# Two-layer graph attention with degree-sorted neighbour gathers and a dense fallback

A Trainium2 kernel in Tile, and a series of changes to it. Each change is traced through the code, then its result is given.

The setup loads 16 adjacency blocks through the sync queue into the 16 `ring` slots, numbers the edges on VectorE, counts degrees on ScalarE and stores the numbered rows to `edges`. It then ranks nodes by degree and scatters each node's id and degree into `meta_d`, from which `order`, `degs` and `orderR` are loaded. The fast path walks units of 128 sorted nodes: GpSimd gathers neighbour rows from `xg` or `qg` into ring tiles, VectorE and ScalarE form the softmax, and TensorE sums the weighted rows with 64x64 identity matmuls into one PSUM bank per row half. A unit with more than 24 slots is split into two parts, which `shares` merges. Tile derives the semaphores from tile accesses, generators driven by `tick` set the order in which work is emitted, and a second, dense path is built beside the fast one.

## The inputs

The reference program's inputs, by name, type and shape:

~~~text
x: float32 [8, 2048, 256]
adj: int32 [2048, 2048]
L0_gnn_W1: float32 [256, 256]
L0_gnn_W2: float32 [256, 256]
L0_gnn_W3: float32 [256, 256]
L1_gnn_W: float32 [256, 256]
L1_gnn_a: float32 [128]
~~~

## The kernel

This version passes the check below. Parts that the changes do not touch are left out, as marked.

~~~python
from collections import deque
from contextlib import ExitStack
import concourse.bass as bass
import concourse.tile as tile
from concourse import mybir
from concourse.bass import ts
from concourse.masks import make_identity
from concourse._compat import with_exitstack
F32 = mybir.dt.float32
BF16 = mybir.dt.bfloat16
I32 = mybir.dt.int32
I16 = mybir.dt.int16
I8 = mybir.dt.int8
AF = mybir.ActivationFunctionType
ALU = mybir.AluOpType
AX = mybir.AxisListType
PSUM = bass.MemoryType.PSUM
AT = bass.IndirectOffsetOnAxis
P = 128
ALPHA = 0.2
EPS = 1e-5
H = 4
D = 64
MASKED = -127.0
DOWN = 2.0**-60
UP = 2.0**60
LOWEST = -3.0e38
SLOTS = (38, 24, 23, 21, 20, 19, 19, 18, 17, 17, 16, 15, 15, 14, 13, 12)
CHUNK = 2
RING = 16
LEAD = 5
FAR = float(2**16)
class Weights:
    def __init__(self, nc, const, tmp, ps_tile, w1, w2, w3, wq, a, C, tag):
        KC = C // P
        self.ident = const.tile([P, P], F32, tag="ident", name=f"{tag}ident")
        make_identity(nc, self.ident)
        self.mhalf = const.tile([P, 1], F32, tag="mhalf", name=f"{tag}mhalf")
        nc.gpsimd.memset(self.mhalf, -0.5)
        self.w3 = const.tile([P, KC, C], F32, tag="w3", name=f"{tag}w3_sb")
        self.wqs = const.tile([P, KC, C + 2 * H], F32, tag="wqs", name=f"{tag}wqs")
        self.A = const.tile([P, KC, C], F32, tag="A", name=f"{tag}A")
        a_bc = const.tile([P, 2 * D], F32, tag="a_bc", name=f"{tag}a_bc")
        w12 = tmp.tile([P, 2, KC, C], F32, tag="t", name=f"{tag}w12")
        for t, src in ((w12[:, 0], w1), (w12[:, 1], w2), (self.w3, w3)):
            nc.scalar.dma_start(t, src.rearrange("(k p) d -> p k d", p=P))
        nc.scalar.dma_start(self.wqs[:, :, :C], wq.rearrange("(k p) d -> p k d", p=P))
        nc.scalar.dma_start(a_bc, a.rearrange("(o d) -> o d", o=1).to_broadcast([P, 2 * D]))
        self.given = w12, a_bc
        self.of = nc, tmp, ps_tile, C, tag
    def products(self):
        nc, tmp, ps_tile, C, tag = self.of
        w12, a_bc = self.given
        KC = C // P
        wT = tmp.tile([P, 2, KC, C], F32, tag="t", name=f"{tag}wT")
        for i in range(2):
            pt = ps_tile(f"{tag}ps_w{i}")
            ptv = pt[:, : KC * C].rearrange("p (k d) -> p k d", k=KC)
            for kd in range(KC):
                for kc in range(KC):
                    nc.tensor.transpose(
                        ptv[:, kd, ts(kc, P)], w12[:, i, kc, ts(kd, P)], self.ident
                    )
            nc.vector.tensor_copy(wT[:, i], ptv)
        pa = ps_tile(f"{tag}ps_A")
        for kc in range(KC):
            for kd in range(KC):
                nc.tensor.matmul(
                    pa[:, ts(kc, C)],
                    lhsT=wT[:, 0, kd, ts(kc, P)],
                    rhs=wT[:, 1, kd, :],
                    start=(kd == 0),
                    stop=(kd == KC - 1),
                )
        nc.vector.tensor_copy(self.A, pa[:, : KC * C].rearrange("p (k d) -> p k d", k=KC))
        for k in range(KC):
            for j in range(2):
                prod = tmp.tile([P, H, D], F32, tag="t", name=f"{tag}wa_{k}_{j}")
                nc.vector.tensor_tensor(
                    prod,
                    self.wqs[:, k, :C].rearrange("p (h d) -> p h d", h=H),
                    a_bc[:, ts(j, D)].unsqueeze(1).to_broadcast([P, H, D]),
                    ALU.mult,
                )
                nc.vector.tensor_reduce(
                    self.wqs[:, k, C + (1 - j) * H : C + (2 - j) * H], prod, AX.X, ALU.add
                )
    def rows_of(self, nc, const, j, C):
        self.wd = const.tile([P, C // P, P], F32, tag="wd", name="wd")
        nc.gpsimd.memset(self.wd, 0.0)
        for k in range(C // P):
            nc.vector.tensor_copy(
                self.wd[:, k, :].rearrange("p (h r) -> p h r", h=H)[:, :, 0],
                self.wqs[:, k, C + (1 - j) * H : C + (2 - j) * H],
            )
@with_exitstack
def fast_path(
    ctx: ExitStack,
# ... lines 99 to 108 left out
):
    nc = tc.nc
    B, N, C = x.shape
    NT = N // P
    KC = C // P
    HB = B // 2
    HC = HB * C
    HG = HB * H
    HW = HC // 2
    CD = C + H
    QW = 2 * CD
    offs = [sum(SLOTS[:t]) for t in range(NT)]
    total = sum(SLOTS)
    const = ctx.enter_context(tc.tile_pool(name="const", bufs=1))
    ring = ctx.enter_context(tc.tile_pool(name="ring", bufs=RING))
    xop = ctx.enter_context(tc.tile_pool(name="xown", bufs=2))
    xrp = ctx.enter_context(tc.tile_pool(name="xres", bufs=3))
    gp = ctx.enter_context(tc.tile_pool(name="g", bufs=2))
    wp = ctx.enter_context(tc.tile_pool(name="wide", bufs=4))
    qp = ctx.enter_context(tc.tile_pool(name="q", bufs=1))
    hsp = ctx.enter_context(tc.tile_pool(name="hs", bufs=2))
    ep = ctx.enter_context(tc.tile_pool(name="e", bufs=3))
    sp = ctx.enter_context(tc.tile_pool(name="small", bufs=4))
    ps = ctx.enter_context(tc.tile_pool(name="ps", bufs=4, space=PSUM))
    psa = ctx.enter_context(tc.tile_pool(name="psa", bufs=4, space=PSUM))
    def ps_tile(name):
        return ps.tile([P, 512], F32, tag="ps", name=name)
    def acc_tile(name):
        return psa.tile([P, 512], F32, tag="acc", name=name)
    def ring_tile(name):
        return ring.tile([P, CHUNK * 2 * QW], F32, tag="ring", name=name)
    def wide_tile(name):
        return wp.tile([P, 2 * QW], F32, tag="t", name=name)
    def gather(dst, table, index):
        nc.gpsimd.indirect_dma_start(
            out=dst, out_offset=None, in_=table, in_offset=AT(ap=index, axis=0),
            bounds_check=table.shape[0] - 1, oob_is_err=False,
        )
    def scatter(group, table, index, src):
        nc.gpsimd.engine_nop()
        ins = nc.gpsimd.indirect_dma_start(
            out=table, out_offset=AT(ap=index, axis=0), in_=src, in_offset=None
        )
        tc.declare_no_dep(ins.ins, group=group, reason="no row is written twice")
        tc.add_to_no_dep_group(group, ins.ins)
    xg = [tc.dram_tile([N, HC], F32, name=f"xg_{h}") for h in range(2)]
    edges = tc.dram_tile([N, N], F32, name="edges")
    x1s = [tc.dram_tile([N, HC], F32, name=f"x1s_{h}") for h in range(2)]
    qg = [tc.dram_tile([N, 2 * QW], F32, name=f"qg_{h}") for h in range(2)]
    own_d = [tc.dram_tile([N, HG], F32, name=f"own_{h}") for h in range(2)]
    meta_d = tc.dram_tile([N, 64], I32, name="meta_d")
    setup = tc.manual_schedule()
    setup.__enter__()
    w = Weights(nc, const, wp, ps_tile, w1, w2, w3, wq, a, C, "")
    ident = w.ident
    adjs = []
    for it in range(NT):
        r = ring_tile(f"adj_{it}")
        nc.sync.dma_start(r[:, :N].bitcast(I32), adj[ts(it, P), :])
        adjs.append(r)
    count = xrp.tile([P, N], I16, tag="xr", name="count")
    nc.gpsimd.iota(count, pattern=[[1, N]], base=1, channel_multiplier=0)
    ids = const.tile([P, NT], F32, tag="ids", name="ids")
    nc.gpsimd.iota(
        ids, pattern=[[P, NT]], base=0, channel_multiplier=1, allow_small_or_imprecise_dtypes=True
    )
    meta = hsp.tile([P, NT, 64], I32, tag="hs", name="meta")
    nc.gpsimd.memset(meta, 0)
    cap = const.tile([P, NT], F32, tag="cap", name="cap")
    for t in range(NT):
        nc.gpsimd.memset(cap[:, t : t + 1], float(SLOTS[t]))
        nc.gpsimd.memset(adjs[t][:, N:], 0.0)
    ones = const.tile([P, P], F32, tag="ones", name="ones")
    nc.gpsimd.memset(ones, 1.0)
    deg = const.tile([P, NT], F32, tag="deg", name="deg")
    junk = hsp.tile([P, N], BF16, tag="hs", name="junk")
    def numbered(v):
        nc.vector.scalar_tensor_tensor(v, v.bitcast(I32), 0.0, count, ALU.is_gt, ALU.mult)
    for it in range(NT):
        v = adjs[it][:, :N]
        numbered(v)
        nc.scalar.activation(junk, v, AF.Sign, accum_out=deg[:, it : it + 1])
        nc.sync.dma_start(edges[ts(it, P), :], v)
        if it == 2:
            for b in range(HB):
                nc.sync.dma_start(xg[0][:, ts(b, C)], x[b])
    key = const.tile([P, NT], F32, tag="key", name="key")
    nc.vector.scalar_tensor_tensor(key, deg, float(N), ids, ALU.mult, ALU.subtract)
    nkey = const.tile([P, NT], F32, tag="nkey", name="nkey")
    nc.vector.tensor_scalar_mul(nkey, key, -1.0)
    spread = ring_tile("spread")[:, :N]
    keys = ring_tile("keys")[:, :N]
    for c in range(NT // 4):
        nc.vector.tensor_tensor(
            spread[:, ts(c, 512)].rearrange("p (t n) -> p t n", t=4),
            ident.unsqueeze(1).to_broadcast([P, 4, P]),
            key[:, ts(c, 4)].unsqueeze(2).to_broadcast([P, 4, P]),
            ALU.mult,
        )
        pk = ps_tile(f"ps_key_{c}")
        nc.tensor.matmul(pk, lhsT=ones, rhs=spread[:, ts(c, 512)], start=True, stop=True)
        nc.scalar.copy(keys[:, ts(c, 512)], pk)
    rank = const.tile([P, NT], F32, tag="rank", name="rank")
    ranki = const.tile([P, NT], I32, tag="ranki", name="ranki")
    sign = const.tile([P, NT // 2], F32, tag="sign", name="sign")
    nc.vector.tensor_copy(meta[:, :, 0], ids)
    nc.vector.tensor_copy(meta[:, :, 1], deg)
    junk1 = ring_tile("junk1")[:, :N]
    for it in range(NT):
        if it % 2 == 0:
            nc.vector.tensor_scalar(
                junk1, keys, key[:, it : it + 1], 0.0, ALU.is_gt, ALU.add,
                accum_out=rank[:, it : it + 1],
            )
            continue
        i = it // 2
        nc.scalar.activation(
            junk, keys, AF.Sign, bias=nkey[:, it : it + 1], accum_out=sign[:, i : i + 1]
        )
        nc.vector.tensor_scalar(
            rank[:, it : it + 1], sign[:, i : i + 1], 0.5, 0.5 * (N - 1), ALU.mult, ALU.add
        )
        nc.vector.tensor_copy(ranki[:, it - 1 : it + 1], rank[:, it - 1 : it + 1])
        for j in (it - 1, it):
            scatter("meta", meta_d[:, :], ranki[:, j : j + 1], meta[:, j, :])
    w.products()
    metas = wp.tile([P, NT, 64], I32, tag="t", name="metas")
    nc.scalar.dma_start(metas, meta_d.rearrange("(t p) n -> p t n", p=P))
    order = const.tile([P, NT], I32, tag="order", name="order")
    nc.vector.tensor_copy(order, metas[:, :, 0])
    degs = const.tile([P, NT], F32, tag="degs", name="degs")
    nc.vector.tensor_copy(degs, metas[:, :, 1])
    orderR = const.tile([P, NT, 2], I32, tag="orderR", name="orderR")
    orderP = const.tile([P, NT, 2], I32, tag="orderP", name="orderP")
    half = const.tile([P, NT, 2], F32, tag="half", name="half")
    oidx = const.tile([P, 2, 2, NT, 2], I32, tag="oidx", name="oidx")
    idx = const.tile([P, total], I32, tag="idx", name="idx")
    neg = const.tile([P, total], F32, tag="neg", name="neg")
    nc.vector.tensor_scalar(
        half.rearrange("p t r -> p (t r)"),
        ids[:, 0:1].to_broadcast([P, 2 * NT]), 63.5, None, ALU.is_gt,
    )
    meta_r = meta_d.rearrange("(t r p) n -> p t r n", r=2, p=64)
    for c in range(2):
        nc.scalar.dma_start(orderR[64 * c : 64 * c + 64], meta_r[:, :, :, 0])
    nc.vector.scalar_tensor_tensor(orderP, orderR, 2.0, half, ALU.mult, ALU.add)
    setup.__exit__(None, None, None)
    ctx.enter_context(tc.manual_schedule(engines={mybir.EngineType.Pool}))
    def checks():
        worst = wide_tile("worst")[:, :P]
        nc.gpsimd.memset(worst, 0.0)
        bad = const.tile([P, 2 * NT], F32, tag="bad", name="bad")
        nc.vector.tensor_tensor(bad[:, :NT], degs, cap, ALU.is_gt)
        nc.vector.tensor_scalar(bad[:, NT:], degs, 0.5, None, ALU.is_lt)
        nc.vector.tensor_reduce(worst[:, 0:1], bad, AX.X, ALU.max)
        yield
        pb = ps_tile("ps_bad")
        nc.tensor.transpose(pb[:, :P], worst, ident)
        yield
        most = const.tile([P, 1], F32, tag="most", name="most")
# ... lines 269 to 278 left out
    def layernorm(y, dst, name):
        st = sp.tile([P, HB, nc.vector.BN_STATS_DIM], F32, tag="st", name=f"st_{name}", bufs=2)
        mv = sp.tile([P, HB, nc.vector.BN_AGGR_DIM], F32, tag="mv", name=f"mv_{name}")
# ... lines 282 to 286 left out
        rstd = sp.tile([P, HB], F32, tag="rstd", name=f"rstd_{name}")
        nc.gpsimd.tensor_scalar_add(rstd, mv[:, :, 1], EPS)
        nc.gpsimd.tensor_tensor(rstd, rstd, w.mhalf.to_broadcast([P, HB]), ALU.pow)
        nmr = sp.tile([P, HB], F32, tag="nmr", name=f"nmr_{name}")
        nc.gpsimd.tensor_scalar_mul(nmr, mv[:, :, 0], -1.0)
        nc.gpsimd.tensor_tensor(nmr, nmr, rstd, ALU.mult)
        yield
        for b in range(HB):
# ... lines 295 to 300 left out
    def transposed(src, name, dst):
        for i in range(2):
            pt = ps_tile(f"ps_t_{name}_{i}")
            for j in range(4):
                nc.tensor.transpose(pt[:, ts(j, P)], src[:, ts(4 * i + j, P)], ident)
            yield
            nc.scalar.copy(dst[:, ts(i, 512)], pt)
        yield
    def projected(srcT, weight, name, evict):
        for i in range(2):
            pp = ps_tile(f"ps_p_{name}_{i}")
            for j in range(2):
                for k in range(KC):
# ... lines 314 to 324 left out
        def __init__(self, layer, h, t):
            self.layer, self.h, self.t = layer, h, t
            self.K = SLOTS[t]
            self.name = f"{layer}_{h}_{t}"
            n = self.K if self.K <= RING * CHUNK * 3 // 4 else -(-self.K // 2)
            self.parts = [(k, min(n, self.K - k)) for k in range(0, self.K, n)]
            self.chunks = [[] for _ in self.parts]
            self.p = [None] * len(self.parts)
            self.m, self.s = [], []
            self.ready = False
# ... lines 335 to 340 left out
    def chunk_job(u, i, c):
        k0, K = u.parts[i]
        n = min(CHUNK, K - c * CHUNK)
        r = ring_tile(f"s_{u.name}_{i}_{c}")
        table = (xg, qg)[u.layer][u.h]
        rows = r[:, : CHUNK * table.shape[1]].rearrange("p (s w) -> p s w", s=CHUNK)
        for s in range(n):
            o = offs[u.t] + k0 + c * CHUNK + s
            gather(rows[:, s, :], table[:, :], idx[:, o : o + 1])
        u.chunks[i].append((rows, n, clock[0]))
    def pump():
        while jobs and credits[0] > 0 and jobs[0][0]():
            credits[0] -= 1
            jobs.popleft()[1]()
    listed = [False] * NT
    loaded = {}
    def list_job(t):
        r = ring_tile(f"nb_{t}")[:, :N]
        if t in up[:3]:
            gather(r.bitcast(I32), adj, order[:, t : t + 1])
        else:
            gather(r, edges[:, :], order[:, t : t + 1])
        loaded[t] = r
    def neighbours(t):
# ... lines 365 to 371 left out
        m = sp.tile([P, 40], F32, tag="m", name=f"m_{t}")
# ... lines 373 to 380 left out
        far = sp.tile([P, 40], F32, tag="far", name=f"far_{t}", bufs=2)[:, :K]
# ... lines 382 to 386 left out
    def before0(u):
        xo = xop.tile([P, HC], F32, tag="xo", name=f"xo_{u.name}")
        gather(xo, xg[u.h][:, :], order[:, u.t : u.t + 1])
        u.xr = xrp.tile([P, 2, HW], F32, tag="xr", name=f"xr_{u.name}")
# ... lines 391 to 398 left out
        yield from transposed(xo, f"x_{u.name}", xT)
        while scored[0] < u.index - 1:
            yield
        u.g = gp.tile([P, HC], F32, tag="g", name=f"g_{u.name}")
        yield from projected(
            xT, w.A, f"g_{u.name}", lambda i, pp: nc.scalar.copy(u.g[:, ts(i, 512)], pp)
        )
        u.ready = True
    def logits0(u):
        while not u.ready:
            yield 0
        for i, (k0, K) in enumerate(u.parts):
            n, o = f"{u.name}_{i}", offs[u.t] + k0
            e = ep.tile([P, HB, K], F32, tag="e", name=f"e_{n}")
            for k in range(K):
                c, s = divmod(k, CHUNK)
                while len(u.chunks[i]) <= c:
                    yield 0
                while clock[0] < u.chunks[i][c][2] + 3:
                    yield 0
                rows = u.chunks[i][c][0]
                for b in range(HB):
                    jt = sp.tile([P, C], BF16, tag="j", name=f"j_{n}_{k}_{b}", bufs=1)
                    nc.vector.tensor_tensor_reduce(
                        out=jt,
                        in0=rows[:, s, ts(b, C)],
                        in1=u.g[:, ts(b, C)],
                        scale=1.0,
                        scalar=0.0,
                        op0=ALU.mult,
                        op1=ALU.add,
                        accum_out=e[:, b, k : k + 1],
                    )
                yield 1
            p = e
            wide = [P, HB, K]
            nc.vector.scalar_tensor_tensor(p, e, ALPHA, e, ALU.mult, ALU.max)
            nc.vector.tensor_tensor(
                p, p, neg[:, o : o + K].unsqueeze(1).to_broadcast(wide), ALU.add
            )
            m = sp.tile([P, HG], F32, tag="m1", name=f"m_{n}")[:, :HB]
            nc.vector.tensor_reduce(m, p, AX.X, ALU.max)
            nc.vector.tensor_tensor(p, p, m.unsqueeze(2).to_broadcast(wide), ALU.subtract)
            nc.scalar.activation(p, p, AF.Exp)
            yield 0
            sm = sp.tile([P, HG], F32, tag="s1", name=f"s_{n}")[:, :HB]
            nc.vector.tensor_reduce(sm, p, AX.X, ALU.add)
            if len(u.parts) == 1:
                nc.vector.reciprocal(sm, sm)
                nc.vector.tensor_tensor(p, p, sm.unsqueeze(2).to_broadcast(wide), ALU.mult)
            u.m.append(m)
            u.s.append(sm)
            u.p[i] = p
            yield 0
    def shares(u, G):
        f = sp.tile([P, 2, HG], F32, tag="f", name=f"f_{u.name}", bufs=1)[:, :, :G]
        top = sp.tile([P, HG], F32, tag="top", name=f"top_{u.name}", bufs=1)[:, :G]
        nc.vector.tensor_tensor(top, u.m[0], u.m[1], ALU.max)
        for i in range(2):
            nc.vector.tensor_tensor(f[:, i, :], u.m[i], top, ALU.subtract)
        nc.scalar.activation(f, f, AF.Exp)
        for i in range(2):
            nc.vector.tensor_tensor(u.s[i], u.s[i], f[:, i, :], ALU.mult)
        nc.vector.tensor_tensor(top, u.s[0], u.s[1], ALU.add)
        nc.vector.reciprocal(top, top)
        nc.vector.tensor_tensor(f, f, top.unsqueeze(1).to_broadcast([P, 2, G]), ALU.mult)
        fs = sp.tile([P, 2, 2, HG // 2], F32, tag="fs", name=f"fs_{u.name}", bufs=1)
        fs = fs[:, :, :, : G // 2]
        for r in range(2):
            rr = slice(64 * r, 64 * r + 64)
            pf = ps_tile(f"ps_f_{u.name}_{r}")[:, :G].rearrange("p (i g) -> p i g", i=2)
            for c in range(2):
                nc.tensor.matmul(
                    pf[64 * c : 64 * c + 64],
                    lhsT=ident[rr, rr],
                    rhs=f[rr, :, ts(c, G // 2)],
                    start=True,
                    stop=True,
                    tile_position=(64 * r, 64 * c),
                )
            nc.vector.tensor_copy(fs[:, :, r, :], pf)
        return fs
    def add_slot(u, acc, k, K, rows, s):
        w_ = (C, CD)[u.layer]
        for c in range(2):
            for r in range(2):
                rr = slice(64 * r, 64 * r + 64)
                nc.tensor.matmul(
                    acc[r][64 * c : 64 * c + 64, :],
                    lhsT=ident[rr, rr],
                    rhs=rows[rr, s, c * 2 * w_ : (c + 1) * 2 * w_].rearrange(
                        "p (j w) -> p j w", j=2
                    )[:, :, :C],
                    start=(k == 0),
                    stop=(k == K - 1),
                    tile_position=(64 * r, 64 * c),
                )
    def sums0(u):
        accs = []
        for i, (k0, K) in enumerate(u.parts):
            while u.p[i] is None:
                yield 0
            acc = [acc_tile(f"acc_{u.name}_{i}_{r}") for r in range(2)]
            for k in range(K):
                c, s = divmod(k, CHUNK)
                rows, n, _ = u.chunks[i][c]
                for b in range(HB):
                    v = rows[:, s, ts(b, C)]
                    nc.scalar.activation(v, v, AF.Copy, scale=u.p[i][:, b, k : k + 1])
                while evictions:
                    evictions.popleft()()
                add_slot(u, acc, k, K, rows, s)
                if s == n - 1:
                    credits[0] += 1
                yield 1
            accs.append(acc)
        def evict():
            u.hs = hsp.tile([P, HC], F32, tag="hs", name=f"hs_{u.name}")
            if len(accs) == 1:
                for r in range(2):
                    nc.scalar.copy(u.hs[:, ts(r, HW)], accs[0][r])
                return
            fs = shares(u, HB)
            for r in range(2):
                for j in range(2):
                    v = u.hs[:, ts(2 * r + j, C)]
                    nc.scalar.activation(
                        v, accs[0][r][:, ts(j, C)], AF.Copy, scale=fs[:, 0, r, j : j + 1]
                    )
                    nc.vector.scalar_tensor_tensor(
                        v, accs[1][r][:, ts(j, C)], fs[:, 1, r, j : j + 1], v, ALU.mult, ALU.add
                    )
        evictions.append(evict)
    def after0(u):
        h, t, n = u.h, u.t, u.name
        while evictions:
            evictions.popleft()()
        hs = u.hs
        hT = wide_tile(f"hT_{n}")
        yield from transposed(hs, f"h_{n}", hT)
        y = wide_tile(f"y0_{n}")[:, :HC]
        def residual(i, pp):
            nc.vector.scalar_tensor_tensor(
                y[:, ts(i, 512)], pp, 0.0, u.xr[:, i, :], ALU.max, ALU.add
            )
        yield from projected(hT, w.w3, f"h_{n}", residual)
        yb = y.rearrange("p (b c) -> p b c", b=HB)
# ... lines 546 to 549 left out
        qrow = qp.tile([P, 2, QW], F32, tag="q", name=f"q_{n}")
        so = sp.tile([P, 2, HG // 2], F32, tag="so", name=f"so_{n}", bufs=2)
        for i in range(HB):
            r, j = divmod(i, 2)
            pq = ps_tile(f"ps_q_{n}_{i}")
            for k in range(KC):
                nc.tensor.matmul(
# ... lines 557 to 565 left out
        for c in range(2):
            nc.sync.dma_start(
                own_d[h][ts(t, P), ts(c, HG // 2)].rearrange("(r p) g -> p r g", r=2),
                so[64 * c : 64 * c + 64],
            )
        def store():
            for r in range(2):
                scatter(
                    f"q{h}",
                    qg[h].rearrange("n (q c) -> (n q) c", q=2),
                    orderP[:, t, r : r + 1],
                    qrow[:, r, :],
                )
            tabled[0] += 1
        late.append((clock[0] + 8, store))
    def before1(u):
        h, t = u.h, u.t
        u.own = sp.tile([P, HG], F32, tag="own", name=f"own_{u.name}")
        nc.sync.dma_start(u.own, own_d[h][ts(t, P), :])
        u.ready = True
        yield
    def logits1(u):
        while not u.ready:
            yield 0
        for i, (k0, K) in enumerate(u.parts):
            n, o = f"{u.name}_{i}", offs[u.t] + k0
            wide = [P, K, HG]
            so = u.own.rearrange("p (b g) -> p b g", b=HB)
            e = ep.tile(wide, F32, tag="e", name=f"e_{n}")
# ... lines 595 to 613 left out
            m = sp.tile([P, HG], F32, tag="m1", name=f"m1_{n}")
# ... lines 615 to 618 left out
            yield 0
            pw = ps_tile(f"p_{n}")[:, : K * HG].rearrange("p (k c) -> p k c", k=K)
            sm = sp.tile([P, HG], F32, tag="s1", name=f"s1_{n}")
            nc.vector.tensor_reduce(sm, p.rearrange("p k c -> p c k"), AX.X, ALU.add)
# ... lines 623 to 631 left out
    def sums1(u):
        u.xr = xrp.tile([P, 2, HW], F32, tag="xr", name=f"xr_{u.name}")
# ... lines 634 to 656 left out
    def after1(u):
        h, t, n = u.h, u.t, u.name
        v = u.accs[0]
        if len(u.accs) == 2:
            fs = shares(u, HG)
            v = wide_tile(f"v_{n}")[:, :HC]
            v = [v[:, ts(r, HW)] for r in range(2)]
            v2 = wide_tile(f"v2_{n}")[:, :HC]
            for r in range(2):
                for i, d in ((0, v[r]), (1, v2[:, ts(r, HW)])):
                    nc.vector.tensor_tensor(
                        d.rearrange("p (a d) -> p a d", d=D),
                        u.accs[i][r].rearrange("p (a d) -> p a d", d=D),
                        fs[:, i, r, :].unsqueeze(2).to_broadcast([P, HG // 2, D]),
                        ALU.mult,
                    )
# ... lines 673 to 724 left out
    def all_logits():
        for u in units:
            yield from logits[u.layer](u)
            scored[0] += 1
    def finish(u):
        yield from after[u.layer](u)
# ... lines 731 to 733 left out
    def tick(limit):
        pump()
        while late and late[0][0] <= clock[0]:
            late.popleft()[1]()
        for _ in range(2):
            if ahead[0] < limit:
                ahead[0] += next(stream, 0)
        for queue in queues:
            for _ in range(min(len(queue), 2)):
                if queue and next(queue[0], queue) is queue:
                    queue.popleft()
        clock[0] += 1
# ... lines 746 to 784 left out
):
    nc = tc.nc
    B, N, C = x.shape
    NT = N // P
    KC = C // P
    NCH = N // 512
    const = ctx.enter_context(tc.tile_pool(name="gconst", bufs=1))
    maskp = ctx.enter_context(tc.tile_pool(name="gmask", bufs=1))
    xp = ctx.enter_context(tc.tile_pool(name="gxrow", bufs=NT))
    widep = ctx.enter_context(tc.tile_pool(name="gwide", bufs=2 * H))
    valp = ctx.enter_context(tc.tile_pool(name="gval", bufs=1))
    tp = ctx.enter_context(tc.tile_pool(name="gt", bufs=4))
    ptp = ctx.enter_context(tc.tile_pool(name="gpT", bufs=2))
    ep = ctx.enter_context(tc.tile_pool(name="gepi", bufs=2))
    sp = ctx.enter_context(tc.tile_pool(name="gsmall", bufs=8))
    ps = ctx.enter_context(tc.tile_pool(name="gps", bufs=3, space=PSUM))
    psa = ctx.enter_context(tc.tile_pool(name="gpsa", bufs=2, space=PSUM))
    def ps_tile(name):
        return ps.tile([P, 1024], F32, tag="ps", name=name)
    def wide_tile(name):
        return widep.tile([P, N], F32, tag="wide", name=name)
    w = Weights(nc, const, tp, ps_tile, w1, w2, w3, wq, a, C, "g")
    w.products()
    w.rows_of(nc, const, 1, C)
    ident = w.ident
    mask = maskp.tile([P, NT, N], I8, tag="mask", name="gmask")
    for it in range(NT):
        t = tp.tile([P, N], I32, tag="t", name=f"gadj_{it}")
        nc.scalar.dma_start(t, adj[ts(it, P), :])
        nc.vector.tensor_scalar(mask[:, it, :], t, 0.0, MASKED, ALU.is_le, ALU.mult)
    def batch(b):
        xrows = []
        for it in range(NT):
            t = xp.tile([P, C], F32, tag="x", name=f"gx_{it}")
            nc.sync.dma_start(t, x[b, ts(it, P), :])
            xrows.append(t)
        def transpose_rows(dst, name):
            for g in range(NT // 4):
                pt = ps_tile(f"gps_x_{name}_{g}").rearrange("p (k n) -> p k n", k=KC)
                for j in range(4):
                    for k in range(KC):
                        nc.tensor.transpose(
                            pt[:, k, ts(j, P)], xrows[4 * g + j][:, ts(k, P)], ident
                        )
                nc.vector.tensor_copy(dst[0][:, ts(g, 512)], pt[:, 0, :])
                nc.scalar.copy(dst[1][:, ts(g, 512)], pt[:, 1, :])
        def transpose_p(t, name):
            pT = ptp.tile([P, NT, P], F32, tag="pT", name=f"gpT_{name}")
            for half in range(2):
                pt = ps_tile(f"gps_t_{name}_{half}").rearrange("p (j n) -> p j n", n=P)
                for j in range(8):
                    nc.tensor.transpose(pt[:, j, :], t[:, ts(half * 8 + j, P)], ident)
                nc.scalar.copy(pT[:, ts(half, 8), :], pt)
            return pT
        def masked_max(t, it, name):
            mx = sp.tile([P, 1], F32, tag="mx", name=f"gmx_{name}")
# ... lines 841 to 850 left out
            nm = sp.tile([P, 1], F32, tag="nm", name=f"gnm_{name}")
            nc.vector.tensor_scalar_mul(nm, mx, -1.0)
            return nm
        def layernorm(y, dst, name):
            st = sp.tile([P, nc.vector.BN_STATS_DIM], F32, tag="st", name=f"gst_{name}")
            nc.vector.bn_stats(st, y)
            mv = sp.tile([P, nc.vector.BN_AGGR_DIM], F32, tag="mv", name=f"gmv_{name}")
            nc.vector.bn_aggr(mv, st)
            rstd = sp.tile([P, 1], F32, tag="rstd", name=f"grstd_{name}")
            nc.gpsimd.tensor_scalar_add(rstd, mv[:, 1:2], EPS)
            nc.gpsimd.tensor_tensor(rstd, rstd, w.mhalf, ALU.pow)
            nc.vector.tensor_scalar(dst, y, mv[:, 0:1], rstd, ALU.subtract, ALU.mult)
        xT = [wide_tile(f"gxT_{k}") for k in range(KC)]
        transpose_rows(xT, "0")
        gT = [wide_tile(f"ggT_{k}") for k in range(KC)]
        for k2 in range(KC):
            for c2 in range(NCH // 2):
                pg = ps_tile(f"gps_g_{k2}_{c2}")
                for j in range(2):
                    for k in range(KC):
# ... lines 871 to 878 left out
        h3 = valp.tile([P, NT, C], F32, tag="val", name="gh3")
        for g in range(NT // 4):
            ph = ps_tile(f"gps_h_{g}").rearrange("p (j d) -> p j d", d=C)
            for j in range(4):
                for k in range(KC):
# ... lines 884 to 891 left out
        for it in range(NT):
            t = tp.tile([P, N], F32, tag="t", name=f"gt0_{it}")
            for half in range(2):
                pe = ps_tile(f"gps_e_{it}_{half}")
                for j in range(2):
                    for k in range(KC):
# ... lines 898 to 907 left out
            sm = sp.tile([P, 1], F32, tag="sm0", name=f"gsm0_{it}")
            nc.scalar.activation(t, t, AF.Exp, bias=nm, accum_out=sm)
            pT = transpose_p(t, f"0_{it}")
            acc = psa.tile([P, 512], F32, tag="acc", name=f"gacc0_{it}")[:, :C]
# ... lines 912 to 915 left out
            rs = sp.tile([P, 1], F32, tag="rs0", name=f"grs0_{it}")
            nc.vector.reciprocal(rs, sm)
            u = ep.tile([P, C], F32, tag="u", name=f"gu0_{it}")
            nc.scalar.activation(u, acc, AF.Relu, scale=rs)
            y = ep.tile([P, C], F32, tag="y", name=f"gy0_{it}")
# ... lines 921 to 924 left out
        dT = tp.tile([P, N], F32, tag="t", name="gdT")
        for c2 in range(NCH // 2):
            pd = ps_tile(f"gps_d_{c2}")
            for j in range(2):
                for k in range(KC):
# ... lines 930 to 937 left out
        q = valp.tile([P, NT, C], F32, tag="val", name="gq")
        s = sp.tile([P, NT, H], F32, tag="s", name="gs", bufs=1)
        for g in range(NT // 2):
            pq = ps_tile(f"gps_q_{g}").rearrange("p (j d) -> p j d", j=2)
            for j in range(2):
                for k in range(KC):
# ... lines 944 to 955 left out
        for h in range(H):
            d1.append(wide_tile(f"gd1_{h}"))
            nc.gpsimd.partition_broadcast(d1[h], dT[32 * h : 32 * h + 1, :])
            d2.append(wide_tile(f"gd2_{h}"))
            nc.vector.tensor_scalar_mul(d2[h], d1[h], ALPHA)
        for it in range(NT):
            sm = sp.tile([P, H], F32, tag="sm1", name=f"gsm1_{it}")
            acc = psa.tile([P, 512], F32, tag="acc", name=f"gacc1_{it}")[:, :C]
            for h in range(H):
                t = tp.tile([P, N], F32, tag="t", name=f"gt1_{it}_{h}")
# ... lines 966 to 979 left out
            rs = sp.tile([P, H], F32, tag="rs1", name=f"grs1_{it}")
            nc.vector.reciprocal(rs, sm)
            u = ep.tile([P, C], F32, tag="u", name=f"gu1_{it}")
# ... lines 983 to 988 left out
            n = ep.tile([P, C], F32, tag="n", name=f"gn_{it}")
            nc.vector.tensor_scalar_min(n, u, 0.0)
            nc.scalar.activation(n, n, AF.Exp)
            y = ep.tile([P, C], F32, tag="y", name=f"gy1_{it}")
# ... lines 993 to 1010 left out
):
    nc = tc.nc
    flagp = ctx.enter_context(tc.tile_pool(name="flag", bufs=1))
    flag = flagp.tile([1, 1], I32, tag="flag", name="flag")
# ... lines 1015 to 1020 left out
_INS = ["x", "adj", "L0_gnn_W1", "L0_gnn_W2", "L0_gnn_W3", "L1_gnn_W", "L1_gnn_a"]
def kernel(**inputs):
    import numpy as _np
    import concourse.bacc as _bacc
    import concourse.tile as _tile
    from concourse import mybir as _mybir
    from concourse.bass_utils import run_bass_kernel_spmd as _run
    nc = _bacc.Bacc("TRN2", target_bir_lowering=False, num_devices=1)
    arrays, args = {}, []
    for name in _INS:
        v = _np.ascontiguousarray(inputs[name])
        arrays[f"in_{name}_dram"] = v
        args.append(
            nc.dram_tensor(
# ... lines 1035 to 1038 left out
    args.append(nc.dram_tensor("out_0_dram", shape, F32, kind="ExternalOutput").ap())
# ... lines 1040 to 1044 left out
~~~

## The check

Each version is built for the chip and then run in the instruction-level simulator with its race detector on. The run must end, and the outputs must be finite and agree with the reference within bounds. A version can fail by a data race (a PSUM bank conflict among them), a semaphore race, a deadlock, NaN or inf, wrong values, a read of memory that it has not written, or a refusal by the build. The simulator fills memory that was never written with NaN and refuses most reads of bytes that still belong to an earlier tile. Tile gives a tile its slot at its first write; tiles of one tag take their slots in the order in which the code first writes them, while other ready work may be reordered; a deadlock over slots is found when the kernel is built.

## Change 1, to the kernel above

~~~diff
--- before.py
+++ after.py
@@ -462,21 +462,21 @@
         nc.vector.tensor_tensor(top, u.s[0], u.s[1], ALU.add)
         nc.vector.reciprocal(top, top)
         nc.vector.tensor_tensor(f, f, top.unsqueeze(1).to_broadcast([P, 2, G]), ALU.mult)
-        fs = sp.tile([P, 2, 2, HG // 2], F32, tag="fs", name=f"fs_{u.name}", bufs=1)
-        fs = fs[:, :, :, : G // 2]
-        for r in range(2):
-            rr = slice(64 * r, 64 * r + 64)
-            pf = ps_tile(f"ps_f_{u.name}_{r}")[:, :G].rearrange("p (i g) -> p i g", i=2)
-            for c in range(2):
+        pf = ps_tile(f"ps_f_{u.name}")[:, : 2 * G].rearrange("p (i r g) -> p i r g", i=2, r=2)
+        for c in range(2):
+            for r in range(2):
+                rr = slice(64 * r, 64 * r + 64)
                 nc.tensor.matmul(
-                    pf[64 * c : 64 * c + 64],
+                    pf[64 * c : 64 * c + 64, :, r, :],
                     lhsT=ident[rr, rr],
                     rhs=f[rr, :, ts(c, G // 2)],
                     start=True,
                     stop=True,
                     tile_position=(64 * r, 64 * c),
                 )
-            nc.vector.tensor_copy(fs[:, :, r, :], pf)
+        fs = sp.tile([P, 2, 2, HG // 2], F32, tag="fs", name=f"fs_{u.name}", bufs=1)
+        fs = fs[:, :, :, : G // 2]
+        nc.vector.tensor_copy(fs, pf)
         return fs
     def add_slot(u, acc, k, K, rows, s):
         w_ = (C, CD)[u.layer]
~~~

The change has `shares` collect all four placement matmuls in one PSUM tile `pf` and empty it with one `tensor_copy` into `fs`. Two things are to be checked: whether the `start=True` matmuls of both row tiles can share one bank and its quadrants without colliding or disturbing each other's columns, and whether `pf`'s `(i r g)` columns are all written and match `fs` in order.

`SLOTS[0]` is 38, above the limit of 24, so that unit has two parts and `evict` calls `shares(u, HB)` with G = 4. `ps_tile` gives `[P, 512]` F32, 2 KiB a partition, so `pf` is one bank. With `c` outside and `r` inside, the first two matmuls have `tile_position` (0, 0) and (64, 0), and both write partitions 0-63 of `pf`, four fp32 columns each.

`start=True` clears bits, not data, and nothing accumulates, so neither disturbs the other's columns. But both matmuls need only `f` and `ident`; once the first has waited for `f`, no wait stands before the second. The PSUM page of the Trainium skill says that different row tiles may not write one bank and quadrant at the same time, that the guard goes by bank and quadrant, not by address, and that software must order them. Here nothing does.

The columns themselves agree: 8 split as `(i r g)` = 2 x 2 x 2, each written for both `c`, in the index order of `fs`. The `tensor_copy` nevertheless takes what two racing writes left.

Verdict: it fails with a data race.

Result: the version failed with a data race.

~~~text
PsumBankConflict: PSUM bank conflict (core 0): PE WRITE(ps_f_0_0_0_9127) and the earlier PE WRITE(ps_f_0_0_0_9127) both use PSUM bank 2, partitions 0-31, and nothing orders them: the earlier instruction is PE instruction #2006 and engine PE is only synchronized with PE instructions through #1945. PSUM collision: two Tensor Engine matmuls from different row tiles (stationary operands at SBUF partitions 0 and 64, tiling mode 64x64) write the same PSUM bank quadrant (partitions 0-63 and 0-63) without ordering. The PE array runs different row tiles of one tiling mode concurrently; on trn2 this is NRT error 1004 (PSUM_COLLISION) at 4 or more fp32 columns per matmul and silently wrong sums at 1-2 columns. Order the two with a semaphore wait, or put them on different banks. (neuron-cc's scheduler fences such pairs, in a pass concourse does not run; Tile serializes the accesses to each PSUM bank.)
[cut]
~~~

## Change 2, to the kernel above

~~~diff
--- before.py
+++ after.py
@@ -172,8 +172,8 @@
     nc.gpsimd.iota(
         ids, pattern=[[P, NT]], base=0, channel_multiplier=1, allow_small_or_imprecise_dtypes=True
     )
-    meta = hsp.tile([P, NT, 64], I32, tag="hs", name="meta")
-    nc.gpsimd.memset(meta, 0)
+    meta = hsp.tile([P, NT, 8], F32, tag="hs", name="meta")
+    nc.gpsimd.memset(meta, 0.0)
     cap = const.tile([P, NT], F32, tag="cap", name="cap")
     for t in range(NT):
         nc.gpsimd.memset(cap[:, t : t + 1], float(SLOTS[t]))
~~~

The change makes `meta` an F32 tile with 8 values per row instead of an I32 tile with 64, leaving `meta_d` and its readers alone. Two things are to be checked: whether `scatter` moves an 8-wide F32 row into the 64-wide I32 rows of `meta_d` with correct addresses and values, and whether every element that `metas` and `orderR` load has been written as an integer.

`scatter` is called for `j` from 0 to 15, each time with 128 row indices and `meta[:, j, :]` as source, now 8 F32 values. The destination is I32, so the transfer also casts; the DMA page of the Trainium skill allows a cast only from GpSimd, which is where `scatter` issues. Ids and degrees are whole numbers up to 2048, exact in F32. The dtype is therefore not what decides; the width is. One call supplies 128 x 8 elements, and all sixteen supply 16,384.

`meta_d` is `[N, 64]` with N = 2048, which makes 131,072 elements, and no other printed line writes it. `nc.scalar.dma_start(metas, meta_d.rearrange("(t p) n -> p t n", p=P))` loads all 64 columns of every row. Waiting for the scatters cannot help: 114,688 of the elements it reads have no writer.

`orderR` takes column 0 alone and comes later. `order` and `degs` use columns 0 and 1, so stale words in the other columns would not hurt a chip, but the check refuses the load of `metas` itself.

Verdict: it reads memory that it has not written, or goes out of bounds.

Result: the version read memory that it had not written, or went out of bounds.

~~~text
RuntimeError: Attempt to read data for DRAM tensor meta_d_106 accessed memory that's partially uninitialized
~~~

## Change 3, to the kernel above

~~~diff
--- before.py
+++ after.py
@@ -189,7 +189,7 @@
         numbered(v)
         nc.scalar.activation(junk, v, AF.Sign, accum_out=deg[:, it : it + 1])
         nc.sync.dma_start(edges[ts(it, P), :], v)
-        if it == 2:
+        if it == 5:
             for b in range(HB):
                 nc.sync.dma_start(xg[0][:, ts(b, C)], x[b])
     key = const.tile([P, NT], F32, tag="key", name="key")
~~~

The change issues the copies of `x[b]` into `xg[0]` after the sixth `edges` store on the sync queue instead of after the third. Two things are to be checked: whether every gather from `xg[0]` still waits for all `HB` column blocks to land, and whether the sync queue's new order leaves no wait that depends on a later entry of that queue.

`xg[0]` is a DRAM tile of 1024 columns, and the loop over `HB` = 4 writes four disjoint blocks of 256 through `ts(b, C)`. Its printed readers are `before0` and `chunk_job`, whose gathers pass the whole table `[:, :]`; both are traced after `setup.__exit__(None, None, None)`, while the copies at `it == 5` are still traced inside the setup loop. Tile therefore sees four writers before any reader, and each gather depends on all four completions. The place in the loop changes when they land, not whether they are awaited.

On the sync queue all 16 `adj` loads come first, one for each of the 16 ring slots. Store `it` waits for `numbered(v)` on VectorE, which needs its own load and `count` from GpSimd's iota. The copies read the input `x` and write a table nobody has touched, so they wait for no engine's result. Stores 6 to 15 now follow them, but no `numbered` call reads `xg`. The tiles `spread`, `keys` and `junk1` take slots that adjacency blocks held, whose stores wait for no later tile. Every wait points to earlier work, so no circle forms.

Verdict: it passes the check.

Result: the version passed the check.
